# A change to a kernel

A Trainium2 kernel in Tile. Each change is traced through the code before it is run; then its result is given, and at the end why.

## The inputs

The reference program's inputs, by name, type and shape:

~~~text
x: float32 [1, 256, 256, 128]
L0_conv_mask: float32 [1, 256, 256]
L0_conv_ln_w: float32 [128]
L0_conv_ln_b: float32 [128]
L0_conv_w_tri: float32 [128, 4]
L0_conv_w_q: float32 [128, 128]
L0_conv_w_k: float32 [128, 128]
L0_conv_w_v: float32 [128, 128]
L0_conv_w_g: float32 [128, 128]
L0_conv_b_g: float32 [128]
L0_conv_w_o: float32 [128, 128]
L0_conv_b_o: float32 [128]
L1_conv_Wa1: float32 [128, 16]
L1_conv_ba1: float32 [16]
L1_conv_Wa2: float32 [128, 16]
L1_conv_ba2: float32 [16]
L1_conv_Wb1: float32 [128, 16]
L1_conv_bb1: float32 [16]
L1_conv_Wb2: float32 [128, 16]
L1_conv_bb2: float32 [16]
L1_conv_ln2_g: float32 [16]
L1_conv_ln2_b: float32 [16]
L1_conv_Wg: float32 [128, 128]
L1_conv_bg: float32 [128]
L1_conv_Wz: float32 [16, 128]
L1_conv_bz: float32 [128]
L2_conv_ln_in_w: float32 [128]
L2_conv_ln_in_b: float32 [128]
L2_conv_Wga: float32 [128, 128]
L2_conv_bga: float32 [128]
L2_conv_Wla: float32 [128, 128]
L2_conv_bla: float32 [128]
L2_conv_Wgb: float32 [128, 128]
L2_conv_bgb: float32 [128]
L2_conv_Wlb: float32 [128, 128]
L2_conv_blb: float32 [128]
L2_conv_ln_o_w: float32 [128]
L2_conv_ln_o_b: float32 [128]
L2_conv_Wgo: float32 [128, 128]
L2_conv_bgo: float32 [128]
L2_conv_Wlo: float32 [128, 128]
L2_conv_blo: float32 [128]
L3_conv_w1: float32 [1, 9, 128, 1]
L3_conv_b1: float32 [1]
L3_conv_w2: float32 [1, 9, 128, 128]
L3_conv_b2: float32 [128]
~~~

## The kernel

This version passes the check below. Parts that the changes do not touch are left out, as marked.

~~~python
from contextlib import ExitStack
import concourse.bass as bass
import concourse.tile as tile
from concourse import mybir
from concourse.masks import make_identity
from concourse._compat import with_exitstack
F32 = mybir.dt.float32
AF = mybir.ActivationFunctionType
ALU = mybir.AluOpType
AX = mybir.AxisListType
DRAM = bass.MemoryType.DRAM
PSUM = bass.MemoryType.PSUM
P = 128
N = 256
D = 128
T = N * N
SC = 2048
NSC = T // SC
CK = 512
NH = 4
HC = 32
PAD = 1024
EPS = 1e-5
INF = 1e9
TAPS = 9
@with_exitstack
def kernel_body(ctx: ExitStack, tc: tile.TileContext, a: dict, out: bass.AP):
    nc = tc.nc
    x_tok = a["x"].rearrange("b i j d -> (b i j) d")
    out_tok = out.rearrange("b i j d -> (b i j) d")
    dram = ctx.enter_context(tc.tile_pool(name="dram", bufs=1, space=DRAM))
    def rows(name, n):
        return dram.tile([n, T + PAD], F32, name=name)[:, 0:T]
    xT = rows("xT", D)
    triD = dram.tile([5, T], F32, name="triD")
    rsD = dram.tile([1, T], F32, name="rsD")
    mbD = dram.tile([N, N], F32, name="mbD")
    x1T = rows("x1T", D)
    abD = rows("abD", 32)
    znD = rows("znD", 16)
    x2T = rows("x2T", D)
    aD = dram.tile([P, D, 2 * N], F32, name="aD")
    bD = dram.tile([P, D, 2 * N], F32, name="bD")
    vrD = dram.tile([1, T], F32, name="vrD")
    rs2D = dram.tile([1, T], F32, name="rs2D")
    rkD = dram.tile([1, T], F32, name="rkD")
# ... lines 47 to 58 stand in the diff
    ones = const.tile([P, P], F32, name="ones")
    nc.gpsimd.memset(ones, 1.0)
    gmat = const.tile([P, 32, 4], F32, name="gmat")
    nc.gpsimd.memset(gmat, 0.25)
    for sign, base in ((1, 0), (-1, 3)):
        nc.gpsimd.affine_select(
            out=gmat, in_=gmat, compare_op=ALU.is_ge, fill=0.0, base=base,
            pattern=[[-4 * sign, 32], [0, 4]], channel_multiplier=sign,
        )
    gmat = gmat.rearrange("p a b -> p (a b)")
    epst = const.tile([P, 1], F32, name="epst")
    nc.vector.memset(epst, EPS)
    def weight(name):
        src = a[name]
        t = const.tile([src.shape[0], src.shape[1]], F32, name=name + "_sb")
        nc.gpsimd.dma_start(t, src)
        return t
    def column(name):
        src = a[name]
        t = const.tile([src.shape[0], 1], F32, name=name + "_sb")
        nc.gpsimd.dma_start(t, src.unsqueeze(1))
        return t
    ln_w, ln_b = column("L0_conv_ln_w"), column("L0_conv_ln_b")
    b_g, b_o = column("L0_conv_b_g"), column("L0_conv_b_o")
    wo = weight("L0_conv_w_o")
    w0 = const.tile([P, 4 * D + NH], F32, name="w0")
    for i, n in enumerate(("q", "k", "v", "g", "tri")):
        nc.gpsimd.dma_start(w0[:, i * D : min((i + 1) * D, 4 * D + NH)], a[f"L0_conv_w_{n}"])
    u1 = const.tile([P, 32], F32, name="u1")
    u2 = const.tile([P, 32], F32, name="u2")
    ub1 = const.tile([P, 1], F32, name="ub1")
    ub2 = const.tile([P, 1], F32, name="ub2")
    for t, b, i in ((u1, ub1, "1"), (u2, ub2, "2")):
        for j, ab in enumerate("ab"):
            nc.gpsimd.dma_start(t[:, 16 * j : 16 * j + 16], a[f"L1_conv_W{ab}{i}"])
            for q in range(4):
                nc.gpsimd.dma_start(
                    b[32 * q + 16 * j : 32 * q + 16 * j + 16, :], a[f"L1_conv_b{ab}{i}"].unsqueeze(1)
                )
    wg1, bg1 = weight("L1_conv_Wg"), column("L1_conv_bg")
    wz0, bz0 = weight("L1_conv_Wz"), column("L1_conv_bz")
    ln2b = column("L1_conv_ln2_b")
    wz4 = const.tile([P, D], F32, name="wz4")
    nc.vector.memset(wz4, 0.0)
    g4 = const.tile([P, 1], F32, name="g4")
    nc.vector.memset(g4, 0.0)
    for q in range(4):
        nc.gpsimd.dma_start(wz4[32 * q : 32 * q + 16, :], a["L1_conv_Wz"])
        nc.gpsimd.dma_start(g4[32 * q : 32 * q + 16, :], a["L1_conv_ln2_g"].unsqueeze(1))
    lniw, lnib = column("L2_conv_ln_in_w"), column("L2_conv_ln_in_b")
    lnow, lnob = column("L2_conv_ln_o_w"), column("L2_conv_ln_o_b")
    W2 = ("ga", "la", "gb", "lb", "go", "lo")
    w2 = const.tile([P, 6, D], F32, name="w2")
    b2w = const.tile([P, 6], F32, name="b2w")
    for i, n in enumerate(W2):
        nc.gpsimd.dma_start(w2[:, i, :], a[f"L2_conv_W{n}"])
        nc.gpsimd.dma_start(b2w[:, i : i + 1], a[f"L2_conv_b{n}"].unsqueeze(1))
    sel = const.tile([P, 32], F32, name="sel")
    nc.vector.tensor_tensor(sel, ident[:, 0:32], ident[:, 32:64], ALU.add)
    nc.vector.tensor_tensor(sel, sel, ident[:, 64:96], ALU.add)
    nc.vector.tensor_tensor(sel, sel, ident[:, 96:128], ALU.add)
    w1 = const.tile([P, 32], F32, name="w1")
    nc.vector.memset(w1, 0.0)
    with nc.allow_non_contiguous_dma(reason="1152 weights"):
        nc.gpsimd.dma_start(w1[:, :TAPS], a["L3_conv_w1"].rearrange("a t c o -> c (a t o)"))
    b1 = const.tile([P, 1], F32, name="b1")
    nc.gpsimd.dma_start(b1, a["L3_conv_b1"].unsqueeze(0).to_broadcast([P, 1]))
# ... lines 126 to 128 left out
    fill = const.tile([TAPS, 2, 8], F32, name="fill")
    nc.vector.memset(fill[:, 0, :], 0.0)
    nc.vector.memset(fill[:, 1, :], -1e30)
    wsum = const.tile([P, TAPS], F32, name="wsum")
    kcol = const.tile([P, 3], F32, name="kcol")
    def store_groups(queue, dst, s, src):
        queue.dma_start(dst[:, s * SC : (s + 1) * SC].rearrange("c (q t) -> q c t", q=4), src)
# ... lines 136 to 139 left out
    def gn_groups(mv, name):
        with tc.tile_pool(name=name + "_ps", bufs=1, space=PSUM) as ps, tc.tile_pool(
# ... lines 142 to 158 left out
    def new_stats(name):
        return stats_pool.tile([P, T // CK, 6], F32, name=name, tag="gn_stats")
# ... lines 161 to 171 left out
    with tc.tile_pool(name="x0", bufs=1) as xres, tc.tile_pool(name="p0", bufs=3) as sb:
        held = {s: xres.tile([P, SC], F32, name=f"x0_{s}") for s in range(RES, NSC)}
        with tc.tile_pool(name="p0ps", bufs=6, space=PSUM) as ps:
            for s in range(NSC):
# ... lines 176 to 180 left out
                for c in range(4):
                    pt = ps.tile([P, P, 4], F32, name="p0_t")
                    for k in range(4):
                        nc.tensor.transpose(pt[:, :, k], xt[:, c, k, :], ident)
# ... lines 185 to 189 left out
        with tc.tile_pool(name="f0", bufs=1) as fsb, tc.tile_pool(name="f0ps", bufs=1, space=PSUM) as ps:
            cen = fsb.tile([P, P], F32, name="f0_c")
            nc.vector.tensor_scalar(cen, ident, -1.0 / D, None, ALU.add)
# ... lines 193 to 196 left out
            for lo, hi in ((0, 4 * D), (4 * D, 4 * D + NH)):
                pc = ps.tile([P, hi - lo], F32, name="f0_pc", tag=f"f0_pc{lo}")
                nc.tensor.matmul(pc, lhsT=cen, rhs=wa[:, lo:hi], start=True, stop=True)
                nc.vector.tensor_copy(w0c[:, lo:hi], pc)
# ... lines 201 to 212 left out
            for lo, hi in ((0, 4), (4, 6)):
                pc = ps.tile([P, (hi - lo) * D], F32, name="f0_pc2", tag=f"f0_pc2{lo}")
                nc.tensor.matmul(
                    pc, lhsT=cen, rhs=wa2[:, lo:hi, :].rearrange("p w d -> p (w d)"), start=True, stop=True
                )
                nc.vector.tensor_copy(w2c_[:, lo:hi, :].rearrange("p w d -> p (w d)"), pc)
# ... lines 219 to 224 left out
            pb2 = ps.tile([P, TAPS + 1], F32, name="f0_ps", tag="f0_pb2")
            nc.tensor.matmul(pb2[:, :TAPS], lhsT=ones, rhs=w1[:, :TAPS], start=True, stop=True)
            nc.vector.tensor_copy(wsum, pb2[:, :TAPS])
            pk = pb2[:, TAPS : TAPS + 1]
            nc.tensor.matmul(pk, lhsT=w2c, rhs=b2, start=True, stop=True)
            nc.vector.tensor_scalar(kcol[:, 0:1], b2, -1.0, None, ALU.mult)
            nc.vector.scalar_tensor_tensor(kcol[:, 1:2], pk, -1.0, b2, ALU.mult, ALU.subtract)
# ... lines 232 to 254 left out
        with tc.tile_pool(name="p1", bufs=2) as wk_sb, tc.tile_pool(
            name="p1ps", bufs=4, space=PSUM
        ) as ps, tc.tile_pool(name="p1pe", bufs=1, space=PSUM) as psE:
# ... lines 258 to 268 left out
            with tc.manual_schedule():
                sums = []
                for i, s in enumerate(order):
# ... lines 272 to 291 left out
                    while len(sums) > (i < NSC - 1):
                        j, sq = sums.pop(0)
# ... lines 294 to 306 left out
            nc.vector.tensor_tensor(var, e2, mean, ALU.subtract)
# ... lines 308 to 315 left out
    rzD = dram.tile([N // 4, 16, N], F32, name="rzD")
# ... lines 317 to 321 left out
    with tc.tile_pool(name="p2c", bufs=1) as cs:
        triT = cs.tile([P, NH, 2, N], F32, name="triT")
        mbT = cs.tile([P, 2, N], F32, name="mbT")
        with tc.tile_pool(name="p2i", bufs=1) as sb, tc.tile_pool(name="p2ips", bufs=2, space=PSUM) as ps:
# ... lines 326 to 338 left out
            for src, dst, h in [(tri[:, h, :, :], triT[:, h, :, :], h) for h in range(NH)] + [(mk, mbT, None)]:
                pt = ps.tile([P, 2, N], F32, name="p2i_t")
                for u in range(2):
                    for t in range(2):
                        nc.tensor.transpose(pt[:, u, t * P : (t + 1) * P], src[:, t, u * P : (u + 1) * P], ident)
# ... lines 344 to 358 left out
        with tc.tile_pool(name="p2", bufs=2) as sb, tc.tile_pool(name="p2e", bufs=6) as eb, tc.tile_pool(
            name="p2S", bufs=2, space=PSUM
        ) as psS, tc.tile_pool(name="p2z", bufs=1, space=PSUM) as psZ, tc.tile_pool(
            name="p2M", bufs=3, space=PSUM
        ) as psM, tc.manual_schedule():
            groups = {}
            rows = {}
            def load(g):
# ... lines 367 to 370 left out
                nc.sync.dma_start(rs, rsD[:, gs].to_broadcast([P, GT]))
# ... lines 372 to 435 left out
            def attend(i0):
# ... lines 437 to 446 left out
                                start=(u == 0), stop=(u == 1),
                            )
                if r0_ == 0:
                    t["z"] = psZ.tile([P, N], F32, name="p2_z")
                for r in (r0_, r0_ + 1):
                    _, es = rows.pop(g * G + r)
                    for h in range(NH):
                        hp = slice(h * HC, (h + 1) * HC)
                        nc.tensor.matmul(
                            t["z"][hp, :], lhsT=hot[:, r, :], rhs=es[:, h, :], start=(r == 0), stop=(r == G - 1)
                        )
            def gate(i0):
                g, r = divmod(i0, G)
                t = groups[g]
                rs_ = slice(r * N, (r + 2) * N)
                nc.vector.scalar_tensor_tensor(
                    t["u"][:, rs_], t["g"][:, rs_], 1.0, t["o"].rearrange("p r n -> p (r n)"), ALU.add, ALU.mult
                )
                if r == 0:
                    return
                rz = sb.tile([P, N], F32, name="p2_rz")
                nc.vector.reciprocal(rz, t["z"])
                for h in range(NH):
                    nc.sync.dma_start(rzD[g, h * G : (h + 1) * G, :], rz[h * HC : h * HC + G, :])
                rb = sb.tile([P, GT], F32, name="p2_rb")
                for h in range(NH):
                    nc.sync.dma_start(
                        rb[h * HC : (h + 1) * HC, :],
                        rzD[g, h * G : (h + 1) * G, :].rearrange("r n -> (r n)").unsqueeze(0).to_broadcast([HC, GT]),
                    )
                t["rb"] = rb
            def divide(g):
                t = groups[g]
                nc.gpsimd.tensor_tensor(t["u"], t["u"], t["rb"], ALU.mult)
            def output(g, c):
                t = groups[g]
                x1 = t["x"][:, c * CK : (c + 1) * CK]
                pd = psM.tile([P, CK], F32, name="p2_mm")
                nc.tensor.matmul(pd, lhsT=woh, rhs=t["u"][:, c * CK : (c + 1) * CK], start=True, stop=True)
                nc.vector.scalar_tensor_tensor(x1, pd, b_o, x1, ALU.add, ALU.add)
            def close(g, c):
                x1 = groups[g]["x"]
                nc.vector.bn_stats(stats1[:, g * 2 + c, :], x1[:, c * CK : (c + 1) * CK])
                if c == 1:
                    nc.sync.dma_start(x1T[:, g * GT : (g + 1) * GT], x1)
                    del groups[g]
            load(0)
            prepare(0)
            tiles(0)
            for c in range(2):
                for what in "qkvg":
                    project(0, what, c)
            load(1)
            prepare(1)
            for j in range(2 * NG + 5):
                g, half = divmod(j, 2)
                now = j < 2 * NG
                back = 0 <= j - 2 < 2 * NG
                nxt = g + 1 if g + 1 < NG else None
                out = (g - 2, 0) if half else (g - 3, 1)
                if not 0 <= out[0] < NG:
# ... lines 508 to 522 stand in the diff
                if half == 1 and g + 2 < NG:
                    load(g + 2)
                if 0 <= 2 * j - 1 < N:
                    weigh(2 * j - 1)
                if now:
                    scores(2 * j)
                    bias(2 * j, 0)
                    bias(2 * j, 1)
                if back:
                    attend(2 * j - 4)
                    gate(2 * j - 4)
                if now:
                    weigh(2 * j)
                    scores(2 * j + 1)
                    bias(2 * j + 1, 0)
                if nxt:
                    project(nxt, "q", half)
                if out:
                    output(*out)
                if now:
                    bias(2 * j + 1, 1)
                if nxt:
                    project(nxt, "k", half)
                    project(nxt, "v", half)
                    project(nxt, "g", half)
                if out:
                    close(*out)
                if half == 0 and 0 <= g - 2 < NG:
                    divide(g - 2)
                if half == 1 and g + 2 < NG:
                    prepare(g + 2)
    flag = const.tile([P, 1], mybir.dt.int32, name="flag")
    with tc.tile_pool(name="chk", bufs=1) as sb, tc.tile_pool(name="chkps", bufs=1, space=PSUM) as ps:
        mv = sb.tile([P, 2], F32, name="chk_mv")
        nc.vector.bn_aggr(mv, stats1.rearrange("p n s -> p (n s)"))
        ok = sb.tile([P, 2], F32, name="chk_ok")
        nc.vector.tensor_scalar(ok, mv, 0.0, 0.0, ALU.mult, ALU.is_equal)
        pn = ps.tile([P, 2], F32, name="chk_n")
        nc.tensor.matmul(pn, lhsT=ones, rhs=ok, start=True, stop=True)
        bad = sb.tile([P, 2], F32, name="chk_bad")
        nc.vector.tensor_scalar(bad, pn, P - 0.5, None, ALU.is_lt)
        nc.vector.tensor_tensor(flag, bad[:, 0:1], bad[:, 1:2], ALU.max)
    again = nc.values_load(flag[0:1, 0:1], min_val=0, max_val=1)
    with tc.If(again > 0):
        general_attention(
            tc, dict(xT=xT, rsD=rsD, mbD=mbD, triD=triD, x1T=x1T),
            dict(wf=wf, wo=wo, b_g=b_g, b_o=b_o, cqkg=cqkg, cv=cv, ctri=ctri, toff=toff, mneg=mneg, ident=ident),
            dram, stats1,
        )
    bz = const.tile([P, 1], F32, name="bz")
    wzc = const.tile([P, D], F32, name="wzc")
    m1, r1 = gn_finish(stats1, "gn1")
    v1 = const.tile([P, 32], F32, name="v1")
    v2 = const.tile([P, 32], F32, name="v2")
    vb1 = const.tile([P, 1], F32, name="vb1")
    vb2 = const.tile([P, 1], F32, name="vb2")
    wgf = const.tile([P, D], F32, name="wgf")
    bgf = const.tile([P, 1], F32, name="bgf")
    with tc.tile_pool(name="f1", bufs=1) as sb, tc.tile_pool(name="f1ps", bufs=1, space=PSUM) as ps:
        for w, wf_, ub, vb, n in ((u1, v1, ub1, vb1, "1"), (u2, v2, ub2, vb2, "2")):
            nc.vector.tensor_scalar(wf_, w, r1, None, ALU.mult)
# ... lines 584 to 586 left out
            nc.vector.tensor_tensor(vb, ub, pb, ALU.subtract)
# ... lines 588 to 590 left out
        nc.vector.tensor_tensor(bgf, bg1, pb, ALU.subtract)
# ... lines 592 to 596 left out
        for q in range(4):
            nc.gpsimd.affine_select(
                out=cen[:, q, :], in_=cen[:, q, :], compare_op=ALU.is_ge, fill=0.0, base=-32 * q,
                pattern=[[0, 32]], channel_multiplier=1,
            )
            nc.gpsimd.affine_select(
                out=cen[:, q, :], in_=cen[:, q, :], compare_op=ALU.is_ge, fill=0.0, base=32 * q + 31,
                pattern=[[0, 32]], channel_multiplier=-1,
            )
        nc.vector.tensor_tensor(cen.rearrange("p q c -> p (q c)"), cen.rearrange("p q c -> p (q c)"), ident, ALU.add)
# ... lines 607 to 612 left out
    with tc.tile_pool(name="x1", bufs=1) as xres, tc.tile_pool(name="xs1", bufs=3) as xsb:
        held = {s: xres.tile([P, SC], F32, name=f"x1_{s}") for s in range(0, NSC, NSC // R1)}
        with tc.tile_pool(name="p3", bufs=3) as sb, tc.tile_pool(name="p3ps", bufs=3, space=PSUM) as ps:
# ... lines 616 to 640 left out
        with tc.tile_pool(name="z", bufs=1) as zb, tc.tile_pool(name="zs", bufs=2) as sb, tc.tile_pool(
            name="zps", bufs=2, space=PSUM
        ) as ps:
# ... lines 644 to 646 left out
            base = zb.tile([P, 2 * N], F32, name="z_base")
            for q in range(4):
                A = sb.tile([P, 4, 2 * N], F32, name="z_A")
# ... lines 650 to 652 left out
                for c in range(4):
                    at = tri_turn(nc, ps, sb, A, c, ident, nc.scalar.copy)
                    pz = tri_multiply(nc, ps, at, B, c).rearrange("p t n -> p (t n)")
                    k = 4 * q + c
                    if k == 0:
                        nc.vector.tensor_copy(base, pz)
                        nc.vector.memset(Z[:, 0, :], 0.0)
                        continue
                    nc.vector.tensor_tensor(Z[:, k, :], pz, base, ALU.subtract)
# ... lines 662 to 676 left out
            for q in range(4):
                zq = Z[:, 4 * q : 4 * q + 4, :]
                nc.vector.tensor_tensor(zq, zq, s1.unsqueeze(1).to_broadcast([P, 4, 2 * N]), ALU.mult)
# ... lines 680 to 683 left out
        with tc.tile_pool(name="p4", bufs=2) as sb, tc.tile_pool(name="p4psg", bufs=2, space=PSUM) as psg, tc.tile_pool(
            name="p4psz", bufs=2, space=PSUM
        ) as psz, tc.manual_schedule():
# ... lines 687 to 703 left out
            for s in range(NSC):
# ... lines 705 to 731 left out
                if len(pending) > 1:
                    finish(*pending.pop(0))
                    if s > 1 and s - 2 not in held:
                        fetch1(*((xsb, "xs", 3) if len(loaded) % 7 < 3 else (sb, "xs2", 4)))
            finish(*pending.pop(0))
# ... lines 737 to 746 left out
    with tc.tile_pool(name="f2", bufs=1) as sb, tc.tile_pool(name="f2ps", bufs=1, space=PSUM) as ps:
# ... lines 748 to 751 left out
    def broadcast_rows(psX, rows, s, name):
        rb = [psX.tile([P, 2, CK], F32, name=name, tag="x") for _ in range(2)]
        for c in range(4):
            nc.tensor.matmul(
                rb[c // 2][:, c % 2, :], lhsT=sel[32 * c : 32 * c + 32, s : s + 1].to_broadcast([32, P]),
# ... lines 757 to 763 left out
    with tc.tile_pool(name="p5", bufs=2) as sb, tc.tile_pool(name="p5psX", bufs=1, space=PSUM) as psX, tc.tile_pool(
        name="p5psM", bufs=3, space=PSUM
    ) as psM, tc.manual_schedule():
# ... lines 767 to 781 left out
        def sums5(b):
            st = psX.tile([P, 2, CK], F32, name="p5_st")
            for j in range(KB):
                s = b * KB + j
                for i, (w, src) in enumerate(((slide2, xs[s]), (slide, sqs[s]))):
                    for c in range(4):
                        nc.tensor.matmul(
                            st[32 * c : 32 * c + 32, i, :], lhsT=w[:, 31 - s : 63 - s],
                            rhs=src[:, c * CK : (c + 1) * CK], start=(j == 0), stop=(j == KB - 1),
# ... lines 791 to 795 left out
            nc.vector.tensor_tensor(var, st[:, 1, :], mean2, ALU.subtract)
# ... lines 797 to 806 left out
        def factor5(b):
            v = vars_.pop(b)
# ... lines 809 to 812 left out
        def spread5(s):
            if s < NSC:
                zns[s] = sb.tile([P, SC], F32, name="p5_zn", bufs=3)
                nc.sync.dma_start(zns[s], rs2D[:, s * SC : (s + 1) * SC].to_broadcast([P, SC]))
        def normalise5(s):
            if s < NSC:
                nc.vector.scalar_tensor_tensor(zns[s], xs[s], m2, zns[s], ALU.subtract, ALU.mult)
# ... lines 820 to 878 left out
    with tc.tile_pool(name="p6", bufs=3) as sb, tc.tile_pool(name="p6s", bufs=1) as ssb, tc.tile_pool(
        name="p6ps", bufs=3, space=PSUM
    ) as ps:
# ... lines 882 to 885 left out
        with tc.manual_schedule():
            quads = {}
            def load6(q):
                if q < D // 4:
                    A = sb.tile([P, 4, 2 * N], F32, name="p6_A")
# ... lines 891 to 894 left out
            def turn6(c):
                return tri_turn(nc, ps, sb, quads[c // 4][0], c % 4, ident, nc.vector.tensor_copy)
            for q in range(3):
                load6(q)
            at = turn6(0)
            for c in range(D):
# ... lines 901 to 904 left out
                pz = tri_multiply(nc, ps, at, quads[q][1], c % 4).rearrange("p t n -> p (t n)")
                at = nxt
# ... lines 907 to 929 left out
    with tc.tile_pool(name="p7", bufs=2) as sb, tc.tile_pool(name="p7psX", bufs=2, space=PSUM) as psX, tc.tile_pool(
        name="p7psM", bufs=2, space=PSUM
    ) as psM, tc.manual_schedule():
# ... lines 933 to 945 left out
                nc.vector.tensor_tensor(kns[s][:, hs], rb[h], ks[s][:, hs], ALU.mult)
            del ks[s]
        def normalise_z(s):
            rb = broadcast_rows(psX, rs2, s, "p7_rz")
            zns[s] = sb.tile([P, SC], F32, name="p7_zn")
            for h in range(2):
                hs = slice(h * H2, (h + 1) * H2)
                nc.vector.scalar_tensor_tensor(zns[s][:, hs], xs[s][:, hs], m2, rb[h], ALU.subtract, ALU.mult)
        def product7(src, w, h):
            pm = psM.tile([P, 2, CK], F32, name="p7_pm")
            for c in range(2):
                k = 2 * h + c
                nc.tensor.matmul(pm[:, c, :], lhsT=w, rhs=src[:, k * CK : (k + 1) * CK], start=True, stop=True)
            return pm.rearrange("p c t -> p (c t)")
        def finish7(s):
            junk = sb.tile([P, SC], F32, name="p7_j", bufs=1)
            nc.scalar.activation(junk, xs[s], AF.Identity, bias=m2neg, accum_out=g1[:, s : s + 1])
            nc.scalar.activation(junk, xs[s], AF.Square, bias=m2neg, accum_out=g2[:, s : s + 1])
            nc.sync.dma_start(x3T[:, s * SC : (s + 1) * SC], xs[s])
            del xs[s]
        for s in range(3):
            load7(s)
        normalise_k(0)
        normalise_z(0)
        for s in range(NSC):
            load7(s + 3)
            gt = sb.tile([P, SC], F32, name="p7_g")
            for h in range(2):
                hs = slice(h * H2, (h + 1) * H2)
                pg = product7(zns[s], wf2[:, 4, :], h)
                nc.scalar.activation(gt[:, hs], pg, AF.Sigmoid, bias=b2w[:, 4:5])
                pl = product7(kns[s], w2c_[:, 5, :], h)
                nc.vector.scalar_tensor_tensor(gt[:, hs], pl, b2w[:, 5:6], gt[:, hs], ALU.add, ALU.mult)
                if s + 1 < NSC:
                    (normalise_k if h else normalise_z)(s + 1)
            nc.gpsimd.tensor_tensor(xs[s], xs[s], gt, ALU.add)
            if s:
                finish7(s - 1)
        finish7(NSC - 1)
    mv3 = const.tile([P, 2], F32, name="mv3")
    d3 = const.tile([P, 2], F32, name="d3")
    nc.vector.tensor_reduce(d3[:, 0:1], g1, AX.X, ALU.add)
    nc.vector.tensor_reduce(d3[:, 1:2], g2, AX.X, ALU.add)
    nc.vector.tensor_scalar(d3, d3, 1.0 / T, None, ALU.mult)
    nc.vector.tensor_tensor(mv3[:, 0:1], d3[:, 0:1], m2, ALU.add)
    nc.vector.tensor_tensor(d3[:, 0:1], d3[:, 0:1], d3[:, 0:1], ALU.mult)
    nc.vector.tensor_tensor(mv3[:, 1:2], d3[:, 1:2], d3[:, 0:1], ALU.subtract)
    m3, r3 = gn_groups(mv3, "gn3")
    rs2_scope.close()
    w1f = const.tile([P, 32], F32, name="w1f")
    nc.vector.tensor_scalar(w1f, w1, r3, None, ALU.mult)
    s0 = const.tile([P, 1], F32, name="s0")
    k0 = const.tile([P, 1], F32, name="k0")
    with tc.tile_pool(name="f3ps", bufs=1, space=PSUM) as ps:
        pb = ps.tile([P, 1], F32, name="f3_s")
        for q in range(4):
            nc.tensor.matmul(pb[32 * q : 32 * q + 32, :], lhsT=w1f, rhs=m3, start=True, stop=True)
        nc.vector.tensor_scalar(s0, pb, -1.0, None, ALU.mult)
        nc.vector.scalar_tensor_tensor(k0, m3, -1.0, r3, ALU.mult, ALU.mult)
    R = 8
    NR = N // R
# ... lines 1007 to 1012 stand in the diff
    ) as psX, tc.manual_schedule():
        x3r = x3T.rearrange("d (h w) -> d h w", w=N)
        xs, zs, pbs, qs, blocks = {}, {}, {}, {}, {}
        ers = [sb.tile([P, CK], F32, name=f"p9_er{i}", bufs=1) for i in range(2)]
        def load9(s):
            if s < NR:
                xs[s] = sb.tile([P, R, N], F32, name="p9_x", bufs=9)
                nc.sync.dma_start(xs[s], x3r[:, s * R : (s + 1) * R, :])
        def taps(x, h0, n):
            pp = psX.tile([P, 2, CK], F32, name="p9_pp", tag="x")
            for c in range(n):
                nc.tensor.matmul(
                    pp[32 * c : 32 * c + 32, 0, :], lhsT=w1f, rhs=x[:, 2 * c : 2 * c + 2, :], start=True, stop=True
                )
            st = sb.tile([P, 2, N], F32, name="p9_st", bufs=3)
            nc.scalar.activation(
# ... lines 1029 to 1090 stand in the diff
            def take(lo, hi, src):
                nc.scalar.activation(zs[s][:, lo:hi, :], src, AF.Identity, bias=k0, scale=r3)
            take(0, 1, xs[s - 1][:, R - 1 : R, :] if s else xe[:, 1:2, :])
            if s + 1 < NR:
                take(1, R, xs[s][:, 0 : R - 1, :])
            else:
                take(1, R - 2, xs[s][:, 0 : R - 3, :])
                take(R - 2, R, xs[s][:, R - 2 : R, :])
        def finish_z(s):
            eb = broadcast_rows(psX, ers[s // 2 % 2], s % 2, "p9_eb")
            zf = zs[s].rearrange("p h w -> p (h w)")
            for h in range(2):
                hs = slice(h * H2, (h + 1) * H2)
                nc.vector.tensor_tensor(zf[:, hs], eb[h], zf[:, hs], ALU.add)
        def product9(src, h):
            pm = psM.tile([P, H, N], F32, name="p9_pm")
            for c in range(2):
                r = h * H + 2 * c
                nc.tensor.matmul(
                    pm[:, 2 * c : 2 * c + 2, :], lhsT=w2c, rhs=src[:, r : r + 2, :], start=True, stop=True
                )
            return pm
        def p_half(s, h):
            rows_ = slice(h * H, (h + 1) * H)
            pm = product9(zs[s], h)
            nc.vector.scalar_tensor_tensor(
                pbs[s][:, rows_, 1:N], pm[:, :, 0 : N - 1], kcol[:, 0:1], zs[s][:, rows_, 1:N], ALU.max, ALU.add
            )
        def residual(s):
            q, pb = qs[s], pbs[s]
            nc.gpsimd.tensor_tensor(q[:, :, 1 : N - 2], q[:, :, 1 : N - 2], pb[:, :, 0 : N - 3], ALU.add)
            nc.gpsimd.tensor_tensor(q[:, :, N - 2 : N], q[:, :, N - 2 : N], pb[:, :, N - 2 : N], ALU.add)
            nc.gpsimd.tensor_tensor(q[:, :, 0:1], q[:, :, 0:1], pb[:, :, N - 1 : N], ALU.add)
        def q_half(s, h):
            rows_ = slice(h * H, (h + 1) * H)
            q = qs[s]
            pm = product9(pbs[s], h)
            nc.vector.scalar_tensor_tensor(
                q[:, rows_, 0 : N - 2], pm[:, :, 0 : N - 2], kcol[:, 1:2], q[:, rows_, 0 : N - 2], ALU.max, ALU.add
            )
            nc.vector.scalar_tensor_tensor(
                q[:, rows_, N - 2 : N - 1], pm[:, :, N - 1 : N], kcol[:, 1:2], q[:, rows_, N - 2 : N - 1],
                ALU.max, ALU.add,
            )
        def emit(s):
            qf = qs.pop(s).rearrange("p h w -> p (h w)")
            ot = sb.tile([P, SC // P, D], F32, name="p9_o")
            for h in range(2):
                pt = psX.tile([P, 2 * H, D], F32, name="p9_pt", tag="x")
                for k in range(2 * H):
                    b = h * 2 * H + k
                    nc.tensor.transpose(pt[:, k, :], qf[:, b * P : (b + 1) * P], ident)
                nc.scalar.copy(ot[:, h * 2 * H : (h + 1) * 2 * H, :], pt)
            nc.sync.dma_start(
                out_tok[s * SC : (s + 1) * SC, :].rearrange("(k p) d -> p k d", p=P), ot
            )
        xe = sb.tile([P, 2, N], F32, name="p9_xe", bufs=1)
        nc.sync.dma_start(xe, x3r[:, N - 2 : N, :])
        for s in range(2):
# ... lines 1150 to 1186 stand in the diff
        for s in range(4, LEAD + 1):
            load9(s)
        finish_z(0)
# ... lines 1190 to 1203 stand in the diff
                qs[s] = sb.tile([P, R, N], F32, name="p9_q", bufs=3)
                nc.scalar.activation(qs[s], xs[s], AF.Identity, bias=kcol[:, 2:3])
                if s + 1 < NR:
                    start_z(s + 1)
# ... lines 1208 to 1216 stand in the diff
                q_half(s - 1, 0)
                q_half(s - 1, 1)
                nc.scalar.activation(
                    qs[s - 1][:, :, N - 1 : N], qs[s - 1][:, :, N - 1 : N], AF.Identity, bias=kcol[:, 1:2]
                )
# ... lines 1222 to 1235 stand in the diff
    nc = tc.nc
    G = 4
    GT = G * N
    qscale = 1.0 / float(HC) ** 0.5
    statD = dram.tile([N // G, P, 12], F32, name="statD")
    with tc.tile_pool(name="gac", bufs=1) as cs, tc.tile_pool(name="ga", bufs=1) as sb, tc.tile_pool(
        name="gae", bufs=2
    ) as eb, tc.tile_pool(name="gaS", bufs=2, space=PSUM) as psS, tc.tile_pool(
        name="gaT", bufs=2, space=PSUM
    ) as psT, tc.tile_pool(name="gaM", bufs=2, space=PSUM) as psM:
        tri = cs.tile([P, NH, 2, N], F32, name="ga_tri")
        nc.sync.dma_start(
            tri.rearrange("p h t n -> p (h t) n"),
            d["triD"][:NH, :].rearrange("h (t p n) -> p (h t) n", p=P, n=N),
        )
        rs = cs.tile([P, 2, N], F32, name="ga_rs0")
        nc.sync.dma_start(rs, d["rsD"].rearrange("o (t p n) -> p (o t) n", p=P, n=N))
        for h in range(NH):
            nc.vector.scalar_tensor_tensor(
                tri[:, h, :, :], tri[:, h, :, :], w["toff"][:, h : h + 1], rs, ALU.add, ALU.mult
            )
            nc.vector.tensor_scalar(tri[:, h, :, :], tri[:, h, :, :], w["ctri"][:, h : h + 1], None, ALU.add)
        bg = cs.tile([P, 1], F32, name="ga_bg")
        nc.vector.tensor_add(bg, w["b_g"], w["cqkg"][:, 2:3])
        with tc.For_i(0, N // G) as g:
            gs = bass.ds(g * GT, GT)
            xn = sb.tile([P, GT], F32, name="ga_xn")
            xr = sb.tile([P, GT], F32, name="ga_xr")
            nc.sync.dma_start(xr, d["xT"][:, gs])
            rb = sb.tile([P, GT], F32, name="ga_rb")
            nc.sync.dma_start(rb, d["rsD"][:, gs].to_broadcast([P, GT]))
            nc.vector.scalar_tensor_tensor(xn, xr, w["mneg"], rb, ALU.add, ALU.mult)
            mb = sb.tile([P, G, N], F32, name="ga_mb")
            nc.sync.dma_start(mb, d["mbD"][bass.ds(g * G, G), :].unsqueeze(0).to_broadcast([P, G, N]))
            qT = sb.tile([P, GT], F32, name="ga_q")
            kT = sb.tile([P, GT], F32, name="ga_k")
            gT = sb.tile([P, GT], F32, name="ga_g")
            v = sb.tile([P, GT // P, D], F32, name="ga_v")
            for c in range(GT // CK):
                cs_ = slice(c * CK, (c + 1) * CK)
                for m, dst in ((0, qT), (1, kT), (3, gT)):
                    pm = psM.tile([P, CK], F32, name="ga_mm")
                    nc.tensor.matmul(
                        pm, lhsT=w["wf"][:, m * D : (m + 1) * D], rhs=xn[:, cs_], start=True, stop=True
                    )
                    if m == 0:
                        nc.vector.tensor_scalar(dst[:, cs_], pm, w["cqkg"][:, 0:1], qscale, ALU.add, ALU.mult)
                    elif m == 1:
                        nc.vector.tensor_scalar(dst[:, cs_], pm, w["cqkg"][:, 1:2], None, ALU.add)
                    else:
                        nc.scalar.activation(dst[:, cs_], pm, AF.Sigmoid, bias=bg)
                pm = psM.tile([P, CK], F32, name="ga_mm")
                for k in range(4):
                    b = c * 4 + k
                    nc.tensor.matmul(
                        pm[:, k * D : (k + 1) * D], lhsT=xn[:, b * P : (b + 1) * P], rhs=w["wf"][:, 2 * D : 3 * D],
                        start=True, stop=True,
                    )
                nc.vector.tensor_tensor(
                    v[:, c * 4 : c * 4 + 4, :], pm.rearrange("p (k d) -> p k d", d=D), w["cv"], ALU.add
                )
# ... lines 1297 to 1299 left out
            for r in range(G):
                o = psM.tile([P, N], F32, name="ga_o", tag="ga_mm")
                for h in range(NH):
# ... lines 1303 to 1311 left out
                    nc.vector.tensor_tensor(e, e, mb[:, r, :].unsqueeze(1).to_broadcast([P, 2, N]), ALU.add)
                    nmax = eb.tile([P, 2], F32, name="ga_nmax")
                    nc.vector.tensor_reduce(nmax, e, AX.X, ALU.max, negate=True)
# ... lines 1315 to 1324 left out
                    for u in range(2):
                        for t in range(2):
                            nc.tensor.transpose(
                                pT[:, u, t * P : (t + 1) * P], e[:, t, u * P : (u + 1) * P], w["ident"]
# ... lines 1329 to 1343 left out
            nc.sync.dma_start(
                statD[bass.ds(g, 1), :, :].rearrange("g p s -> p (g s)"), st.rearrange("p c s -> p (c s)")
# ... lines 1346 to 1349 left out
def tri_turn(nc, ps, sb, A, c, ident, evacuate):
    Ac = A[:, c, :].rearrange("p (t k u) -> p t u k", t=2, u=2)
    pa = ps.tile([P, 2, N], F32, name="tp_a")
    for u in range(2):
        for t in range(2):
            nc.tensor.transpose(pa[:, u, t * P : (t + 1) * P], Ac[:, t, u, :], ident)
    at = sb.tile([P, 2, N], F32, name="tp_at")
    evacuate(at, pa)
    return at
def tri_multiply(nc, ps, at, B, c):
    Bc = B[:, c, :].rearrange("p (u n) -> p u n", u=2)
    pz = ps.tile([P, 2, N], F32, name="tp_z")
    for t in range(2):
        for u in range(2):
            nc.tensor.matmul(
                pz[:, t, :], lhsT=at[:, u, t * P : (t + 1) * P], rhs=Bc[:, u, :], start=(u == 0), stop=(u == 1)
# ... lines 1366 to 1399 left out
~~~

## The check

Each version is built for the chip and then run in the instruction-level simulator with its race detector on. The run must end, and the outputs must be finite and agree with the reference within bounds. A version can fail by a data race, a semaphore race, a deadlock, NaN or inf, wrong values, a read of memory that it has not written, or a refusal by the build. The simulator fills memory that was never written with NaN and refuses most reads of bytes that still belong to an earlier tile. Tile gives a tile its slot at its first write; tiles of one tag take their slots in the order in which the code first writes them, while other ready work may be reordered; a deadlock over slots is found when the kernel is built.

## Change 1, to the kernel above

~~~diff
--- before.py
+++ after.py
@@ -47,12 +47,12 @@
     kD = rows("kD", D)
     x3T = rows("x3T", D)
     NP = N + 8
-    SP_ = (N + 2) * NP
+    SP_ = (N + 2) * NP + 8
     sD = dram.tile([1, TAPS * (SP_ + 1)], F32, name="sD")
     sD_tap = sD[:, 0 : TAPS * SP_].rearrange("o (k t) -> (o k) t", k=TAPS)
     sD_shift = sD.rearrange("o (k t) -> (o k) t", k=TAPS)
-    tD = dram.tile([N + 2, N], F32, name="tD")
-    eD = dram.tile([1, T], F32, name="eD")
+    tD = dram.tile([1, (N + 2) * NP], F32, name="tD")
+    eD = dram.tile([1, N * NP], F32, name="eD")
     const = ctx.enter_context(tc.tile_pool(name="const", bufs=1))
     ident = const.tile([P, P], F32, name="ident")
     make_identity(nc, ident)
@@ -508,15 +508,17 @@
                     out = None
                 if j == 20:
                     nc.sync.dma_start(
-                        sD_tap.rearrange("k (h w) -> k h w", w=NP)[:, :, 0:8],
+                        sD_tap[:, 8:].rearrange("k (h w) -> k h w", w=NP)[:, :, 0:8],
                         fill[:, 0:1, :].to_broadcast([TAPS, N + 2, 8]),
                     )
+                    nc.sync.dma_start(sD_tap[:, 0:8], fill[:, 0, :])
                     nc.sync.dma_start(
-                        sD_tap[:, 8:NP].rearrange("k (a w) -> k a w", w=8),
+                        sD_tap[:, 16 : 8 + NP].rearrange("k (a w) -> k a w", w=8),
                         fill[:, 1:2, :].to_broadcast([TAPS, N // 8, 8]),
                     )
                     nc.sync.dma_start(
-                        tD[1:2, :].rearrange("o (a w) -> o a w", w=8), fill[0:1, 0:1, :].to_broadcast([1, N // 8, 8])
+                        tD[:, NP : 2 * NP].rearrange("o (a w) -> o a w", w=8),
+                        fill[0:1, 0:1, :].to_broadcast([1, NP // 8, 8]),
                     )
                 if half == 0 and nxt:
                     tiles(nxt)
@@ -1007,6 +1009,7 @@
     H = R // 2
     BR = 16
     NB = N // BR
+    BW = NP // 8
     LEAD = 6
     with tc.tile_pool(name="p9", bufs=2) as sb, tc.tile_pool(name="p9psM", bufs=2, space=PSUM) as psM, tc.tile_pool(
         name="p9psX", bufs=2, space=PSUM
@@ -1029,62 +1032,66 @@
                 st[0 : 32 * n].rearrange("p h w -> p (h w)"), pp[0 : 32 * n, 0, :], AF.Identity, bias=s0[0 : 32 * n]
             )
             for c in range(n):
-                at = 8 + (h0 + 2 * c + 1) * NP
+                at = 16 + (h0 + 2 * c + 1) * NP
                 nc.sync.dma_start(
                     sD_tap[:, at : at + 2 * NP].rearrange("k (h w) -> k h w", w=NP)[:, :, 0:N],
                     st[32 * c : 32 * c + TAPS],
                 )
-        def load_taps(St, b, up, lo, hi, width, at):
-            for q in range(8):
-                first = (b * BR + lo - up + 1) * NP + 32 * q + (40 - width) // 2
-                src = sD_shift[:, first : first + (hi - lo) * NP].rearrange("k (h w) -> h k w", w=NP)
-                nc.sync.dma_start(St[BR * q + lo : BR * q + hi, :, at : at + width], src[:, :, 0:width])
+        def load_taps(St, row, up, width, at, lo=0):
+            n = P - lo
+            src = sD_shift[:, 0:BW]
+            first = 8 + (row - up + 1) * NP + (BW - width) // 2
+            nc.sync.dma_start(
+                St[lo:P, :, at : at + width],
+                bass.AP(
+                    tensor=src.tensor, offset=src.offset + first, ap=[[BW, n], [SP_ + 1, TAPS], [1, width]]
+                ),
+            )
         def load_block(b):
-            St = sb.tile([P, TAPS, 72], F32, name="p9_S")
-            load_taps(St, b, 1, 0, BR, 40, 32)
-            load_taps(St, b, 0, 0, BR, 32, 0)
+            St = sb.tile([P, TAPS, 2 * BW + 8], F32, name="p9_S")
+            load_taps(St, b * BR, 1, BW + 8, BW)
+            load_taps(St, b * BR, 0, BW, 0)
             blocks[b] = dict(St=St)
-        def t_rows(h):
-            return tD.rearrange("h (q w) -> q h w", w=32)[:, h + 2 : h + 2 + BR, :]
+        def image_rows(d, row, n=BR):
+            return d[:, row * NP : (row + n) * NP].rearrange("o (p w) -> p (o w)", w=BW)
         def sum_taps(b):
             k = blocks[b]
-            k["acc"] = sb.tile([P, 72], F32, name="p9_acc")
+            k["acc"] = sb.tile([P, 2 * BW + 8], F32, name="p9_acc")
             nc.vector.tensor_reduce(k["acc"], k["St"].rearrange("p k w -> p w k"), AX.X, ALU.add)
-            k["t"] = sb.tile([P, 40], F32, name="p9_t")
-            nc.vector.scalar_tensor_tensor(k["t"], k["acc"][:, 32:72], b1, inside, ALU.add, ALU.mult)
+            k["t"] = sb.tile([P, BW + 8], F32, name="p9_t")
+            nc.vector.scalar_tensor_tensor(k["t"], k["acc"][:, BW:], b1, inside, ALU.add, ALU.mult)
             nc.vector.tensor_scalar(k["t"], k["t"], 0.0, None, ALU.max)
         def keep_t(b):
-            k = blocks[b]
-            nc.sync.dma_start(t_rows(b * BR - 1), k["t"][:, 4:36])
-            k["t2"] = sb.tile([P, 32], F32, name="p9_t2")
-            nc.sync.dma_start(k["t2"], t_rows(b * BR - 2))
+            nc.sync.dma_start(image_rows(tD, b * BR + 1), blocks[b]["t"][:, 4 : 4 + BW])
+        def load_t(b):
+            t2 = blocks[b]["t2"] = sb.tile([P, BW], F32, name="p9_t2")
+            nc.sync.dma_start(t2, image_rows(tD, b * BR))
         def image_u(b):
             k = blocks[b]
-            t = k["t"][:, 0:32]
-            nine = bass.AP(tensor=t.tensor, offset=t.offset, ap=[list(t.ap[0]), [1, 32], [1, TAPS]])
-            prod = sb.tile([P, 32, TAPS], F32, name="p9_prod", bufs=1)
-            nc.vector.tensor_tensor(prod, nine, wsum.unsqueeze(1).to_broadcast([P, 32, TAPS]), ALU.mult)
-            k["u"] = sb.tile([P, 32], F32, name="p9_u")
+            t = k["t"][:, 0:BW]
+            nine = bass.AP(tensor=t.tensor, offset=t.offset, ap=[list(t.ap[0]), [1, BW], [1, TAPS]])
+            prod = sb.tile([P, BW, TAPS], F32, name="p9_prod", bufs=1)
+            nc.vector.tensor_tensor(prod, nine, wsum.unsqueeze(1).to_broadcast([P, BW, TAPS]), ALU.mult)
+            k["u"] = sb.tile([P, BW], F32, name="p9_u")
             nc.vector.tensor_reduce(k["u"], prod, AX.X, ALU.add)
-            nc.vector.tensor_tensor(k["u"], k["u"], k["acc"][:, 0:32], ALU.add)
+            nc.vector.tensor_tensor(k["u"], k["u"], k["acc"][:, 0:BW], ALU.add)
             nc.vector.tensor_scalar(k["u"], k["u"], b1, 0.0, ALU.add, ALU.max)
         def image_e(b):
             k = blocks.pop(b)
-            e = sb.tile([P, 32], F32, name="p9_e")
+            e = sb.tile([P, BW], F32, name="p9_e")
             nc.vector.tensor_tensor(e, k["u"], k["t2"], ALU.add)
-            e_rows = eD.rearrange("o (h q w) -> q (o h) w", q=8, w=32)
             if b < NB - 1:
-                nc.sync.dma_start(e_rows[:, b * BR : (b + 1) * BR, :], e)
+                nc.sync.dma_start(image_rows(eD, b * BR), e)
             else:
-                for q in range(8):
-                    p0 = BR * q
-                    nc.sync.dma_start(e_rows[q, N - BR : N - 2, :], e[p0 : p0 + BR - 2, :])
-                    nc.sync.dma_start(e_rows[q, N - 2 : N - 1, :], e[p0 + BR - 1 : p0 + BR, :])
-                    nc.sync.dma_start(e_rows[q, N - 1 : N, :], k["t"][p0 + BR - 1 : p0 + BR, 4:36])
+                nc.sync.dma_start(image_rows(eD, N - BR, BR - 2), e[0 : P - 16, :])
+                nc.sync.dma_start(image_rows(eD, N - 2, 1), e[P - 8 : P, :])
+                nc.sync.dma_start(image_rows(eD, N - 1, 1), k["t"][P - 8 : P, 4 : 4 + BW])
+        def load_e(b):
+            e_chunks = eD.rearrange("o (s c h w) -> c (o s) h w", c=4, h=2, w=NP)
             for c in range(4):
                 nc.sync.dma_start(
-                    ers[b % 2][32 * c : 32 * c + 2, :],
-                    eD.rearrange("o (s c t) -> c (o s) t", c=4, t=CK)[c, 2 * b : 2 * b + 2, :],
+                    ers[b % 2][32 * c : 32 * c + 2, :].rearrange("s (h w) -> s h w", h=2),
+                    e_chunks[c, 2 * b : 2 * b + 2, :, 4 : 4 + N],
                 )
         def start_z(s):
             zs[s] = sb.tile([P, R, N], F32, name="p9_z", bufs=3)
@@ -1150,37 +1157,32 @@
             load9(s)
         for er in ers:
             nc.gpsimd.memset(er, 0.0)
-        S0 = sb.tile([P, TAPS, 72], F32, name="p9_S")
+        S0 = sb.tile([P, TAPS, 2 * BW + 8], F32, name="p9_S")
         nc.vector.memset(S0, 0.0)
-        inside = sb.tile([P, 40], F32, name="p9_in", bufs=1)
+        col = sb.tile([P, 1], F32, name="p9_col", bufs=1)
+        inside = sb.tile([P, BW + 8], F32, name="p9_in", bufs=1)
         nc.vector.memset(inside, 1.0)
-        nc.gpsimd.affine_select(
-            out=inside[:, 0:4], in_=inside[:, 0:4], compare_op=ALU.is_ge, fill=0.0, base=-BR,
-            pattern=[[0, 4]], channel_multiplier=1,
-        )
-        nc.gpsimd.affine_select(
-            out=inside[:, 36:40], in_=inside[:, 36:40], compare_op=ALU.is_ge, fill=0.0, base=P - BR - 1,
-            pattern=[[0, 4]], channel_multiplier=-1,
-        )
+        nc.vector.tensor_reduce(col, ident.rearrange("p (r q) -> p q r", q=8)[:, 0, :], AX.X, ALU.add)
+        nc.vector.tensor_scalar(inside[:, 0:8], inside[:, 0:8], col, None, ALU.subtract)
+        nc.vector.tensor_reduce(col, ident.rearrange("p (r q) -> p q r", q=8)[:, 7, :], AX.X, ALU.add)
+        nc.vector.tensor_scalar(inside[:, BW:], inside[:, BW:], col, None, ALU.subtract)
         taps(xe, N - 2, 1)
         for s in range(2):
             taps(xs[s], s * R, 4)
         start_z(0)
-        load_taps(S0, NB - 1, 1, BR - 1, BR, 40, 32)
+        load_taps(S0, N - 1, 1, BW, BW + 4, P - 8)
         blocks[-1] = dict(St=S0)
         load_block(0)
         for s in range(2, 4):
             load9(s)
         sum_taps(-1)
-        t254 = blocks.pop(-1)["t"]
-        for q in range(8):
-            nc.sync.dma_start(
-                tD[0:1, 32 * q : 32 * q + 32], t254[BR * q + BR - 1 : BR * q + BR, 4:36]
-            )
+        nc.sync.dma_start(image_rows(tD, 0, 1), blocks.pop(-1)["t"][P - 8 : P, 4 : 4 + BW])
         sum_taps(0)
         keep_t(0)
+        load_t(0)
         image_u(0)
         image_e(0)
+        load_e(0)
         for s in range(2, 4):
             taps(xs[s], s * R, 4)
         load_block(1)
@@ -1190,14 +1192,20 @@
         sum_taps(1)
         keep_t(1)
         image_u(1)
+        load_t(1)
         image_e(1)
         for s in range(4, LEAD):
             taps(xs[s], s * R, 4)
+        load_e(1)
         load_block(2)
         load9(LEAD + 1)
         for s in range(NR + 2):
             load9(s + 8)
             b = s // 2 + 2
+            if s % 2 == 1 and b < NB:
+                load_t(b)
+            if s % 2 == 0 and 2 < b <= NB:
+                load_e(b - 1)
             if s < NR:
                 pbs[s] = sb.tile([P, R, N], F32, name="p9_pb")
                 nc.scalar.activation(pbs[s][:, :, 0:1], zs[s][:, :, 0:1], AF.Identity, bias=kcol[:, 0:1])
@@ -1208,9 +1216,6 @@
                 p_half(s, 0)
                 p_half(s, 1)
                 del xs[s]
-            if s % 2 == 0 and b < NB:
-                sum_taps(b)
-                keep_t(b)
             if s + 1 < NR:
                 finish_z(s + 1)
             if 0 < s <= NR:
@@ -1222,14 +1227,17 @@
                 del pbs[s - 1], zs[s - 1]
             if s < NR:
                 residual(s)
+            if b < NB:
+                if s % 2 == 0:
+                    sum_taps(b)
+                    keep_t(b)
+                    image_u(b)
+                else:
+                    image_e(b)
             if s + LEAD < NR:
                 taps(xs[s + LEAD], (s + LEAD) * R, 4)
-            if s % 2 == 0 and b < NB:
-                image_u(b)
-            if s % 2 == 1 and b < NB:
-                image_e(b)
-                if b + 1 < NB:
-                    load_block(b + 1)
+            if s % 2 == 1 and b + 1 < NB:
+                load_block(b + 1)
             if s > 1:
                 emit(s - 2)
 def general_attention(tc, d, w, dram, stats1):
~~~

### Trace

1. The diff in order.
   - `SP_` grows by 8. `tD` becomes `[1, (N+2)*NP]` and `eD` becomes `[1, N*NP]`.
   - The fills at `j == 20` move by 8. One 8-wide fill is added, and the `tD` fill now covers `NP` elements.
   - `BW = NP // 8` is added.
   - `taps` stores at 16 instead of 8.
   - `load_taps` becomes one DMA through a hand-built `bass.AP`.
   - The image tiles change width: `p9_S` 74, `p9_acc` 74, `p9_t` 41, and `p9_t2`/`p9_u`/`p9_e` 33. `p9_prod` is 33 by 9.
   - `load_t`, `image_rows` and `load_e` are split out.
   - `inside` is built from `ident` through a new tile `col`.
   - In the main loop `load_t` and `load_e` move to the top, and `sum_taps`, `keep_t`, `image_u` and `image_e` move after `residual`.

2. Numbers: NP = 264, BW = 33 and 8*33 = 264 exactly. SP_ = 258*264 + 8 = 68120. Partition p is now 8*row + q, where it was 16*q + row.

3. Fills. `sD_tap[:, 8:]` has 68112 = 258*264 elements, so the `(h w)` split is exact, and the `[9,258,8]` source matches. `sD_tap[:, 0:8]` takes `fill[:, 0, :]`, `[9,8]`. `16 : 8 + NP` is 256 = 32*8. The `tD` fill is 264 = 33*8. `taps` puts pixel (h, w) at 16 + (h+1)*264 + w. The last call, h0 + 2c = 254, slices up to 16 + 257*264 = 67864, inside 68120. So every index of a tap's image from 0 through the end pads has a writer.

4. Does the tap read stay inside written bytes? Tap k steps by SP_+1, so position y reads `sD_tap[k, y + k]`. Block 15, up=0: first = 8 + 241*264, and 128 pieces of 33 end before 8 + 257*264. With k = 8 the last index is 8 + 257*264 + 7, the last pad of segment 257, which is filled. Block 0, up=1: first = 8 - 4 = 4, in the new zero fill. For up=1, q=7 reaches offset 231 + 36 + 8 = 275, which is 11 into the next segment: four pixels of a row inside the same block.

5. Are those rows stored before the load? At odd s, `load_block(b + 1)` with b = (s-1)/2 + 2 needs slices s+5 and s+6. `taps(xs[s + LEAD])` with LEAD 6 is coded just before. At s=1 that is block 3, slices 6 and 7. Block 0 follows taps of 0 and 1, block 1 those of 2 and 3, block 2 those of 4 and 5. At s=25 block 15 needs 30 and 31, and `taps` of 31 is in that trip. The pool tile's accesses are ordered by Tile.

6. Is the hand-built source legal? Its dims are `[33,n]`, `[68121,9]`, `[1,width]` against a destination `[n,9,width]`; shapes agree. Width 41 over step 33 makes source rows overlap. The Trainium skill's DMA page forbids a repeated element only in a destination and says a source may repeat. The destination takes partitions from dim 0. The last dim is contiguous.

7. `load_taps(S0, N - 1, 1, BW, BW + 4, P - 8)`: arguments are width 33, at 37, lo 120. n = 8, first = 8 + 255*264, the segment of image row 254. `taps(xe, N - 2, 1)` wrote it. Columns 37 to 69 of `S0` are filled, and the rest is the memset zero. Only `t[P - 8 : P, 4 : 4 + BW]` is used, which is acc columns 37 to 69. It closes.

8. Mask. Piece q, t column j is offset x = 33q + j - 4. The centre tap (k=4) is a pixel for 4 <= x < 260. For q=0 this asks j >= 8, so columns 0:8 must be zero. For q=7, x = 227 + j, so j < 33 and columns 33:41 must be zero. q=1 starts at 29 and q=6 ends at 234, so no others. `col` sums `ident[p, 8r]`, which is 1 where p % 8 == 0, and 1 - 1 gives 0; the second pair does the same for 7. `col` is written twice on VectorE, and Tile tracks that reuse. Segment 0 sums at most nine times -1e30, finite in fp32, and relu leaves 0.

9. `image_u`: nine taps over 33 columns read j + 8 <= 40, the exact width of `t`. Column j of `u` is x = 33q + j, the same offset as `acc[:, 0:BW]`, whose first has no -4.

10. Do the `tD` rows agree? `keep_t(b)` writes rows 16b+1 to 16b+16, and `load_t(b)` reads 16b to 16b+15. Row 16b comes from `keep_t(b - 1)`, and row 0 from the `S0` store. Order: `load_t(0)` and `load_t(1)` follow their `keep_t`. In the loop `keep_t(b)` is at even s and `load_t(b)` at the top of the next odd s, before `image_e(b)` pops the block. s=27 is the last, b=15.

11. Can `rearrange("o (p w) -> p (o w)")` merge o with w when o's stride is not 33? o has size 1. The kernel's `statD[bass.ds(g, 1), :, :].rearrange("g p s -> p (g s)")` merges a size-1 dim of stride 1536 with a 12-long one, so the form builds.

12. `eD`. Stores put x at row*264 + x. `load_e` splits (s c h w) with 4*2*264, so s = 32, and takes 4:260, exactly the valid x. Destination `[2,2,256]` is 512 wide. In block 15, `e[0 : P - 16]` is 112 = 14*8 rows of pieces, then one row from `e` and one from `t`; these are the rows the old code chose.

13. `ers` timing. `finish_z(s + 1)` uses block (s+1)//2. `load_e(0)` and `load_e(1)` precede the loop. At s=2, b=3, `load_e(2)` follows `image_e(2)` at s=1 and serves slices 4 and 5, used at s=3 and 4. Its buffer `ers[0]` was last read for slice 1 at s=0. At s=28, b=16, `load_e(15)` follows `image_e(15)` at s=27, and slice 30 is wanted at s=29. Buffer `ers[1]` was last read for slice 27 at s=26.

14. Slots under `manual_schedule`. `p9_S`, `p9_t`, `p9_acc` and `p9_t2` have two. `load_block(b + 1)` reuses the slot of b-1, already summed. `t2` of b reuses that of b-2, consumed by `image_e(b - 2)`. Sync DMAs wait only on work coded earlier, so no cycle appears. Growth is a few hundred bytes; the total cannot be formed, since constants are left out.

15. Forecast: no fault follows from the printed lines. The riskiest access is the overlapping `bass.AP` read of `sD`. It is closed by the pad and -1e30 fills together with `at = 16 + (h0 + 2 * c + 1) * NP`, which cover every index it reaches. The residual doubt is how the builder handles that AP on a DRAM tile.

Verdict before the run: it passes the check (chance of passing: 85 in 100).

### Result

The version passed the check. It also gave the right result on a Trainium2 chip.

## Why change 1 passed

A near version produced NaN or inf:

~~~text
NonfiniteError: sD_72 has 10 nan elements, 0.026304713804713803%
~~~

From that version to this one:

~~~diff
--- before.py
+++ after.py
@@ -48,5 +48,5 @@
     x3T = rows("x3T", D)
     NP = N + 8
-    SP_ = (N + 2) * NP
+    SP_ = (N + 2) * NP + 8
     sD = dram.tile([1, TAPS * (SP_ + 1)], F32, name="sD")
     sD_tap = sD[:, 0 : TAPS * SP_].rearrange("o (k t) -> (o k) t", k=TAPS)
@@ -509,9 +509,10 @@
                 if j == 20:
                     nc.sync.dma_start(
-                        sD_tap.rearrange("k (h w) -> k h w", w=NP)[:, :, 0:8],
+                        sD_tap[:, 8:].rearrange("k (h w) -> k h w", w=NP)[:, :, 0:8],
                         fill[:, 0:1, :].to_broadcast([TAPS, N + 2, 8]),
                     )
+                    nc.sync.dma_start(sD_tap[:, 0:8], fill[:, 0, :])
                     nc.sync.dma_start(
-                        sD_tap[:, 8:NP].rearrange("k (a w) -> k a w", w=8),
+                        sD_tap[:, 16 : 8 + NP].rearrange("k (a w) -> k a w", w=8),
                         fill[:, 1:2, :].to_broadcast([TAPS, N // 8, 8]),
                     )
@@ -1032,5 +1033,5 @@
             )
             for c in range(n):
-                at = 8 + (h0 + 2 * c + 1) * NP
+                at = 16 + (h0 + 2 * c + 1) * NP
                 nc.sync.dma_start(
                     sD_tap[:, at : at + 2 * NP].rearrange("k (h w) -> k h w", w=NP)[:, :, 0:N],
@@ -1040,5 +1041,5 @@
             n = P - lo
             src = sD_shift[:, 0:BW]
-            first = (row - up + 1) * NP + (BW + 8 - width) // 2
+            first = 8 + (row - up + 1) * NP + (BW - width) // 2
             nc.sync.dma_start(
                 St[lo:P, :, at : at + width],
@@ -1091,5 +1092,5 @@
                 nc.sync.dma_start(
                     ers[b % 2][32 * c : 32 * c + 2, :].rearrange("s (h w) -> s h w", h=2),
-                    e_chunks[c, 2 * b : 2 * b + 2, :, 0:N],
+                    e_chunks[c, 2 * b : 2 * b + 2, :, 4 : 4 + N],
                 )
         def start_z(s):
@@ -1163,12 +1164,12 @@
         nc.vector.memset(inside, 1.0)
         nc.vector.tensor_reduce(col, ident.rearrange("p (r q) -> p q r", q=8)[:, 0, :], AX.X, ALU.add)
-        nc.vector.tensor_scalar(inside[:, 0:4], inside[:, 0:4], col, None, ALU.subtract)
+        nc.vector.tensor_scalar(inside[:, 0:8], inside[:, 0:8], col, None, ALU.subtract)
         nc.vector.tensor_reduce(col, ident.rearrange("p (r q) -> p q r", q=8)[:, 7, :], AX.X, ALU.add)
-        nc.vector.tensor_scalar(inside[:, 29:], inside[:, 29:], col, None, ALU.subtract)
+        nc.vector.tensor_scalar(inside[:, BW:], inside[:, BW:], col, None, ALU.subtract)
         taps(xe, N - 2, 1)
         for s in range(2):
             taps(xs[s], s * R, 4)
         start_z(0)
-        load_taps(S0, N - 1, 1, BW + 8, BW, P - 8)
+        load_taps(S0, N - 1, 1, BW, BW + 4, P - 8)
         blocks[-1] = dict(St=S0)
         load_block(0)
~~~

The change is likeliest to break in the `width` 33, `up=0` call of `load_taps`. Tap k is read k elements later, so the last piece runs past the block's last row. Now `first = 8 + (row - up + 1) * NP + (BW - width) // 2`. For block 0 that is 8 + 264. The 128 pieces of 33 span 16*264, so tap 8 ends at 8 + 17*264 + 7. That is the last of the eight pads which `sD_tap[:, 8:].rearrange("k (h w) -> k h w", w=NP)[:, :, 0:8]` fills at `j == 20`. No pixel of row 16, not yet stored, is touched. Block 15 ends likewise, in the pads of segment 257.

The near version added `(BW + 8 - width) // 2`, which is 4, while its pads held only offsets 0 to 7 of a segment. Tap k then ended at offset 3 + k: taps 5 to 8 read 1, 2, 3 and 4 elements past the pads, 10 in all. The message's 10 NaN at 0.0263% gives 38016 elements, which is 128*9*33, exactly this load. Block 0 is the likely one, since it is coded first; the message does not name it. The rule that unwritten memory holds NaN is the check's. Starting 4 earlier relative to the pads puts the extra reach before the block, so `SP_` gained 8 and `sD_tap[:, 0:8]` its own fill.

The trace in hindsight. The forecast was right. Step 4 decided it: it ran the shifted read to tap 8 and ended on "the last pad of segment 257", with step 3 naming the writer. It worked block 15 only for `up=0`; block 0, the earliest `up=0` load, ends the same way in segment 17. The result settles the doubts of steps 6, 11 and 15: the overlapping `bass.AP` source and the `"o (p w) -> p (o w)"` merge both build and read the right values. Step 14 formed no space total because constants are left out; the build found room.

To carry over. When a shifted, overlapping read is regrouped so that pieces run on from row to row, compute the last index of the last tap for the first block and the last, and find the store or fill that wrote it before that load.
